# A change to a kernel

A Trainium2 kernel in Tile for eight cores. Each change is traced through the code before it is run; then its result is given, and at the end why.

## The inputs

From the reference program:

~~~python
kernel_name = 'mk_seq_postln_d1_jaxref_r8_343fdb'
_drawn_inputs = setup_float32
def setup_float32(seed: int=0):
    np.random.seed(seed)
    _w = jnp.asarray
    def _L0_attn_setup():
        import jax, jax.numpy as jnp
        import numpy as np
        NUM_HEADS = 16
        HIDDEN = 128
        HEAD_DIM = HIDDEN // NUM_HEADS
        B, L = (2, 256)
        key = jax.random.key(0)
        ks = jax.random.split(key, 5)
        scale = 1.0 / np.sqrt(HIDDEN)
        return {'x': jax.random.normal(ks[0], (B, L, HIDDEN), dtype=jnp.float32), 'Wq': jax.random.normal(ks[1], (HIDDEN, HIDDEN), dtype=jnp.float32) * scale, 'Wk': jax.random.normal(ks[2], (HIDDEN, HIDDEN), dtype=jnp.float32) * scale, 'Wv': jax.random.normal(ks[3], (HIDDEN, HIDDEN), dtype=jnp.float32) * scale, 'Wo': jax.random.normal(ks[4], (HIDDEN, HIDDEN), dtype=jnp.float32) * scale}
    _L0_attn_in = _L0_attn_setup()
    def _L0_ffn_setup():
        import jax, jax.numpy as jnp
        import numpy as np
        B, L, D = (2, 128, 128)
        HID, E, K = (256, 8, 2)
        key = jax.random.key(0)
        ks = jax.random.split(key, 4)
        std = 0.02
        return {'x': jax.random.normal(ks[0], (B, L, D), dtype=jnp.float32), 'router_scale': jnp.ones((D,), dtype=jnp.float32), 'router_w': jax.random.normal(ks[1], (D, E), dtype=jnp.float32) * std, 'gating_w': jax.random.normal(ks[2], (E, 2, HID, D), dtype=jnp.float32) * std, 'linear_w': jax.random.normal(ks[3], (E, HID, D), dtype=jnp.float32) * std, 'per_expert_scale': jnp.ones((E,), dtype=jnp.float32)}
    _L0_ffn_in = _L0_ffn_setup()
    _d = {'L0_attn_x': _L0_attn_in['x'], 'L0_attn_Wq': _L0_attn_in['Wq'], 'L0_attn_Wk': _L0_attn_in['Wk'], 'L0_attn_Wv': _L0_attn_in['Wv'], 'L0_attn_Wo': _L0_attn_in['Wo'], 'L0_ffn_router_scale': _L0_ffn_in['router_scale'], 'L0_ffn_router_w': _L0_ffn_in['router_w'], 'L0_ffn_gating_w': _L0_ffn_in['gating_w'], 'L0_ffn_linear_w': _L0_ffn_in['linear_w'], 'L0_ffn_per_expert_scale': _L0_ffn_in['per_expert_scale']}
    _x0 = _d['L0_attn_x']
    _d['L0_attn_x'] = jax.random.normal(jax.random.fold_in(jax.random.key(0), 1), (1, 2048, 128), dtype=_x0.dtype)
    del _x0
    return _d
def setup_float32(seed=0):
    import zlib
    import numpy as np
    out = dict(_drawn_inputs(seed))
    spreads = {'L0_ffn_router_scale': (1.0, 0.6), 'L0_ffn_per_expert_scale': (1.0, 0.6)}
    factors = {'L0_attn_Wq': 3.459,
     'L0_ffn_router_w': 8.0,
     'L0_ffn_gating_w': 8.0,
     'L0_ffn_linear_w': 8.0}
    for name, (base, spread) in spreads.items():
        noise = np.random.default_rng([zlib.crc32(name.encode()), seed]).standard_normal(out[name].shape)
        drawn = base * np.exp(spread * noise) if base else spread * noise
        out[name] = jnp.asarray(drawn.astype(out[name].dtype))
    for name, factor in factors.items():
        out[name] = (out[name] * factor).astype(out[name].dtype)
    return out
def setup_inputs():
    return {k: jnp.asarray(v).astype(jnp.bfloat16) for k, v in setup_float32(0).items()}
~~~

## The kernel

This version passes the check below.

~~~python
from contextlib import ExitStack
import numpy as np
import ml_dtypes
import concourse.bass as bass
import concourse.tile as tile
from concourse import mybir
from concourse.libnrt import (
    PhysicalAddress,
    get_dma_mask_from_physical,
    logical_to_physical_core_id,
)
BF = mybir.dt.bfloat16
F32 = mybir.dt.float32
F16 = mybir.dt.float16
SCALE = 0.125
ALU = mybir.AluOpType
ACT = mybir.ActivationFunctionType
N = 8
P = 128
E = 8
def input_shard_spec():
    return {"L0_attn_x": (None, ("core_a", "core_b", "hbm"), None)}
def chip_plan(arm):
    node = arm.node_id_4 & 1
    base = arm.logical - arm.logical % N
    me = arm.logical % N
    phys = [logical_to_physical_core_id(base + r, node, trn_type="TRN2") for r in range(N)]
    assert phys[me] % 8 == arm.pa.pnc
    return me, phys
def dst_of(ap, phys, sem):
    pa = PhysicalAddress.from_phys(phys)
    return bass.Dst(ap, rid=pa.rid, pnc=pa.pnc, write_sem=sem)
def bits(mask, n, taken):
    out = 0
    for e in range(16):
        if n and (mask >> e) & 1 and not (taken >> e) & 1:
            out |= 1 << e
            n -= 1
    assert n == 0
    return out
def spread_masks(me, phys):
    taken, masks = 0, {}
    far = [r for r in range(N) if get_dma_mask_from_physical(phys[me], phys[r]) != 0xFFFF]
    for r in far + [r for r in range(N) if r not in far]:
        m = bits(get_dma_mask_from_physical(phys[me], phys[r]), 2, taken)
        taken |= m
        masks[r] = m
    return masks
def const_table():
    i = np.arange(P)
    causal = (i[:, None] % 64 <= np.arange(64)[None, :]).astype(np.float32)
    block = (i[:, None] // 8 == np.arange(16)[None, :]).astype(np.float32)
    block = np.repeat(block[:, :, None], 9, axis=2).reshape(P, 144)
    hm = ((i[:, None] // 8) % 4 == np.arange(4)[None, :]).astype(np.float32)
    iota = np.tile(np.arange(8)[None, :], (P, 2)).astype(np.float32)
    pad = np.zeros((P, 28), np.float32)
    return np.concatenate([causal, block, hm, iota, pad], axis=1).astype(ml_dtypes.bfloat16)
def kernel(tc, ins, outs):
    body(tc, ins, outs)
def body(tc, ins, outs):
    nc = tc.nc
    x = ins["L0_attn_x"][0]
    out = outs[0][0]
    v, s, g, pe = nc.vector, nc.scalar, nc.gpsimd, nc.tensor
    eng = mybir.EngineType
    order = ExitStack()
    order.enter_context(tc.manual_schedule(engines={eng.PE, eng.Pool, eng.SP, eng.DVE, eng.Activation}))
    with (
        tc.tile_pool(name="sb", bufs=1) as sb,
        tc.tile_pool(name="wk", bufs=3) as wk,
        tc.tile_pool(name="pA", bufs=4, space=bass.MemoryType.PSUM) as pA,
        tc.tile_pool(name="pB", bufs=2, space=bass.MemoryType.PSUM) as pB,
        tc.tile_pool(name="pY", bufs=2, space=bass.MemoryType.PSUM) as pY,
    ):
        def bank(name, pool=pA):
            return pool.tile([P, 512], F32, tag="t", name=name)
        def bankh(name, pool=pB, dt=BF):
            return pool.tile([P, 1024], dt, tag="t", name=name)
        cst_d = nc.inline_tensor(const_table(), name="cst")
        cst = sb.tile([P, 256], BF, name="cst")
        xr = sb.tile([P, 2, P], BF, name="xr")
        wst = sb.tile([P, 4, P], BF, name="wst")
        gw = sb.tile([P, E, 2, 2, P], BF, name="gw")
        lw = sb.tile([P, E, 2, P], BF, name="lw")
        rw = sb.tile([P, E], BF, name="rw")
        rs = sb.tile([P, 1], BF, name="rs")
        pes = sb.tile([P, E], BF, name="pes")
        gsrc = ins["L0_ffn_gating_w"][:].rearrange("e t (p c) d -> p (e t) (c d)", c=2)
        lsrc = ins["L0_ffn_linear_w"][:].rearrange("e (p c) d -> p e (c d)", c=2)
        nc.sync.dma_start(out=xr[:].rearrange("p i d -> p (i d)"), in_=x.rearrange("(p i) d -> p (i d)", i=2))
        nc.scalar.dma_start(out=wst[:, 0, :], in_=ins["L0_attn_Wk"][:, :])
        nc.sync.dma_start(out=wst[:, 2, :], in_=ins["L0_attn_Wv"][:, :])
        nc.scalar.dma_start(out=wst[:, 1, :], in_=ins["L0_attn_Wq"][:, :])
        nc.sync.dma_start(out=cst[:], in_=cst_d[:, :])
        nc.sync.dma_start(out=wst[:, 3, :], in_=ins["L0_attn_Wo"][:, :])
        def load_gating(q):
            return nc.sync.dma_start(
                out=gw[:, 2 * q : 2 * q + 2].rearrange("p e t c d -> p (e t) (c d)"), in_=gsrc[:, 4 * q : 4 * q + 4]
            )
        def load_linear(q):
            return nc.sync.dma_start(
                out=lw[:, 4 * q : 4 * q + 4].rearrange("p e c d -> p e (c d)"), in_=lsrc[:, 4 * q : 4 * q + 4]
            )
        def behind(load, ins):
            tc.add_manual_dep(
                load.ins, ins.ins.name, mybir.DependencyInfo(mybir.DependencyClass.Sync, mybir.DependencyReason.DATA),
                reason="the exchange goes ahead of the later loads",
            )
        load_gating(0)
        load_gating(1)
        nc.sync.dma_start(out=rw[:], in_=ins["L0_ffn_router_w"][:, :])
        nc.sync.dma_start(out=rs[:], in_=ins["L0_ffn_router_scale"][:].unsqueeze(1))
        nc.sync.dma_start(out=pes[:], in_=ins["L0_ffn_per_expert_scale"][:].unsqueeze(0).to_broadcast([P, E]))
        load_gating(2)
        load_gating(3)
        causal, block, hmask = cst[:, 0:64], cst[:, 64:208], cst[:, 208:212]
        iota = cst[:, 212:228].rearrange("p (k e) -> p k e", k=2)
        ident = sb.tile([P, P], BF, name="ident")
        ident16 = sb.tile([P, P], F16, name="ident16")
        cenb = sb.tile([P, P], BF, name="cenb")
        cen = sb.tile([P, P], F32, name="cen")
        slots = sb.tile([P, N, 9], F32, name="slots")
        every = sb.tile([P, 2, 4, 256], BF, name="every")
        zero = sb.tile([2, 32], F16, name="zero")
        junk = sb.tile([2, N, 32], F16, name="junk")
        ones = sb.tile([1, P], BF, name="ones")
        one3 = sb.tile([3, P], BF, name="one3")
        epsc = sb.tile([3, 1], BF, name="epsc")
        parts, left = [], float(np.sqrt(np.float64(1e-5) * P))
        for _ in range(3):
            parts.append(float(np.asarray(left, ml_dtypes.bfloat16)))
            left -= parts[-1]
        onec = sb.tile([1, 256], BF, name="onec")
        vext = sb.tile([P, 2, 16, 9], F16, name="vext")
        nhalf = sb.tile([P, 1], F32, name="nhalf")
        neg1 = sb.tile([P, 1], F32, name="neg1")
        g.memset(ident[:], 1.0)
        g.affine_select(ident[:], ident[:], [[-1, P]], ALU.is_equal, 0.0, base=0, channel_multiplier=1)
        g.memset(slots[:], 0.0)
        g.memset(zero[:], 0.0)
        v.memset(onec[:], SCALE)
        v.memset(ones[:], 1.0)
        v.memset(every[:].rearrange("p i a d -> p (i a d)").bitcast(F32), 0.0)
        stack = ExitStack()
        cc = stack.enter_context(tc.collective(replica_groups=[list(range(N))], shared_outs=[slots[:], every[:], junk[:]], sems=3))
        v.memset(neg1[:], float(np.log(SCALE) - 1.0))
        v.tensor_copy(ident16[:], ident[:])
        v.tensor_scalar(cen[:], ident[:], -1.0 / P, None, op0=ALU.add)
        v.tensor_copy(cenb[:], cen[:])
        v.tensor_scalar(cen[:], cen[:], ((1.0 + 1e-6) * P) ** -0.5, None, op0=ALU.mult)
        v.memset(one3[:], 1.0)
        g.memset(vext[:, :, :, 8:9], 1.0)
        g.memset(nhalf[:], -0.5)
        g.memset(epsc[:], 0.0)
        for k in range(3):
            g.affine_select(epsc[:], epsc[:], [[0, 1]], ALU.not_equal, parts[k], base=-k, channel_multiplier=1)
        xT = sb.tile([P, 256], BF, name="xT")
        xTp = sb.tile([P, 2, P], BF, name="xTp")
        wT = sb.tile([P, 3, P], BF, name="wT")
        woT = sb.tile([P, P], F16, name="woT")
        pk = bank("pk")
        pv = bank("pv")
        pq = bank("pq")
        warm = bank("warm")
        def keep_warm(n):
            for _ in range(n):
                pe.matmul(warm[:, 0:128], lhsT=ident[:], rhs=ident[:], start=True, stop=True)
        pe.matmul(pk[:, 0:256], lhsT=ones[:], rhs=onec[:], start=True, stop=False)
        pe.matmul(pq[:, 0:256], lhsT=ones[:], rhs=onec[:], start=True, stop=False)
        keep_warm(11)
        pt = bankh("pt")
        pwk, pwv, pwq = bankh("pwk", pY), bankh("pwv", pY), bankh("pwq")
        for i in range(2):
            pe.transpose(pt[:, i * 128 : i * 128 + 128], xr[:, i, :], ident[:])
        v.tensor_copy(xT[:].rearrange("d (p i) -> d i p", i=2), pt[:, 0:256].rearrange("d (i p) -> d i p", i=2))
        keep_warm(1)
        pe.transpose(pwk[:, 0:128], wst[:, 0, :], ident[:])
        s.mul(wT[:, 0, :], pwk[:, 0:128], SCALE)
        pe.transpose(pwv[:, 0:128], wst[:, 2, :], ident[:])
        v.tensor_copy(wT[:, 2, :], pwv[:, 0:128])
        keep_warm(3)
        for i in range(2):
            pe.matmul(pk[:, i * 128 : i * 128 + 128], lhsT=xT[:, i * 128 : i * 128 + 128], rhs=wT[:, 0, :], start=False, stop=(i == 1))
        ek = wk.tile([P, 256], F32, name="ek")
        s.activation(ek[:], pk[:, 0:256], ACT.Exp, bias=neg1[:], scale=1.0 / SCALE)
        for i in range(2):
            pe.matmul(pv[:, i * 128 : i * 128 + 128], lhsT=xT[:, i * 128 : i * 128 + 128], rhs=wT[:, 2, :], start=True, stop=True)
        v.tensor_copy(vext[:, :, :, 0:8], pv[:, 0:256].rearrange("p (i h e) -> p i h e", i=2, e=8))
        pe.transpose(pwq[:, 0:128], wst[:, 1, :], ident[:])
        s.mul(wT[:, 1, :], pwq[:, 0:128], SCALE)
        phk = sb.tile([P, 2, P], F16, name="phk")
        v.scalar_tensor_tensor(phk[:].rearrange("p i d -> p (i d)"), ek[:], SCALE, pk[:, 0:256], op0=ALU.min, op1=ALU.max)
        keep_warm(5)
        pe.matmul(pq[:, 0:256], lhsT=wT[:, 1, :], rhs=xT[:], start=False, stop=True)
        pe.matmul(warm[:, 256:384], lhsT=wst[:, 3, :], rhs=cenb[:], start=True, stop=True)
        pst = bank("pst", pB)
        ve = vext[:].rearrange("p i h e -> p i (h e)")
        for i in range(2):
            pe.matmul(pst[:, 0:144], lhsT=phk[:, i, :], rhs=ve[:, i], start=(i == 0), stop=(i == 1))
        own = wk.tile([P, 16, 9], F32, name="own")
        mine = sb.tile([P, 9], F32, name="mine")
        v.tensor_tensor(own[:].rearrange("p h e -> p (h e)"), pst[:, 0:144], block, op=ALU.mult)
        eq = wk.tile([P, 256], F32, name="eq")
        s.activation(eq[:], pq[:, 0:256], ACT.Exp, bias=neg1[:], scale=1.0 / SCALE)
        qT = sb.tile([P, 256], F16, name="qT")
        v.scalar_tensor_tensor(qT[:], eq[:], SCALE, pq[:, 0:256], op0=ALU.min, op1=ALU.max)
        made_mine = v.tensor_reduce(mine[:], own[:].rearrange("p h e -> p e h"), mybir.AxisListType.X, ALU.add)
        behind(load_linear(0), made_mine)
        load_linear(1)
        rwf = sb.tile([P, E], F32, name="rwf")
        g.tensor_tensor(rwf[:], rw[:], rs[:].to_broadcast([P, E]), op=ALU.mult)
        for arm in tc.SwitchCoreId([mybir.EngineType.Pool], n=256):
            me, phys = chip_plan(arm)
            masks = spread_masks(me, phys)
            tr = []
            for r in range(N):
                m = masks[r]
                if r > me:
                    tr.append(bass.RemoteDMATransfer(dma_engine_mask=m, srcs=[mine[:]], dsts=[dst_of(slots[:, me, :], phys[r], cc.sems[0].sem)]))
                else:
                    tr.append(bass.RemoteDMATransfer(dma_engine_mask=m, srcs=[zero[:]], dsts=[dst_of(junk[:, me, :], phys[r], cc.sems[0].sem)]))
            cc.remote_dma_fused(tr)
        pkT = bankh("pkT", dt=F16)
        for i in range(2):
            pe.transpose(pkT[:, i * 128 : i * 128 + 128], phk[:, i, :], ident16[:])
        kT = sb.tile([P, 256], F16, name="kT")
        s.copy(kT[:], pkT[:, 0:256])
        s.copy(woT[:], warm[:, 256:384])
        qx = sb.tile([P, 4, 256], F16, name="qx")
        def spread_q(e, i):
            for j in range(4):
                e.tensor_scalar(qx[:, j, i * 128 : i * 128 + 128], qT[:, i * 128 : i * 128 + 128], hmask[:, j : j + 1], None, op0=ALU.mult)
        spread_q(v, 0)
        g.tensor_tensor(
            qx[:, :, 128:256], qT[:, 128:256].unsqueeze(1).to_broadcast([P, 4, P]),
            hmask.unsqueeze(2).to_broadcast([P, 4, P]), op=ALU.mult,
        )
        pre = sb.tile([P, 3, 144], F16, name="pre")
        pss = bank("pss", pB)
        def sum_states():
            for c, (i, n) in enumerate(((0, 64), (0, 128), (1, 64))):
                pe.matmul(pss[:, c * 144 : c * 144 + 144], lhsT=phk[0:n, i, :], rhs=ve[0:n, i], start=True, stop=True)
        def pre_states(lo, n):
            v.tensor_tensor(
                pre[:, lo : lo + n], pss[:, lo * 144 : (lo + n) * 144].rearrange("p (c f) -> p c f", c=n),
                block.unsqueeze(1).to_broadcast([P, n, 144]), op=ALU.mult,
            )
        class T:
            pass
        tl = [T(), T()]
        gT = sb.tile([P, E, 2, 2, P], BF, name="gT")
        pg = [None] * 4
        def turn_gating(k):
            pg[k] = bankh("pg", pY)
            for c in range(8):
                e = 2 * k + c // 4
                pe.transpose(pg[k][:, c * 128 : c * 128 + 128], gw[:, e, c % 4 // 2, c % 2, :], ident[:])
        def copy_gating(k):
            s.copy(gT[:, 2 * k : 2 * k + 2].rearrange("p e t c h -> p (e t c h)"), pg[k][:])
        def load_gelu():
            tiny = sb.tile([1, 1], F32, name="tiny")
            s.activation(tiny[:], gT[0:1, 5, 1, 1, 127:128], ACT.Gelu_apprx_tanh)
        rh = sb.tile([P, 2, E], BF, name="rh")
        wa = sb.tile([P, 2, E], BF, name="wa")
        pesh = sb.tile([P, E], F32, name="pesh")
        def router_weights():
            tl[0].pr = pr = bank("pr", pB)
            pe.matmul(pr[:, 0:8], lhsT=cen[:], rhs=rwf[:], start=True, stop=True)
        def split(dst, lo, k):
            pr = tl[0].pr[:, lo : lo + 8]
            if k == 0:
                v.tensor_copy(dst[:, 0, :], pr)
            else:
                v.tensor_tensor(dst[:, 1, :], pr, dst[:, 0, :], op=ALU.subtract)
        def router_weights2():
            pr = tl[0].pr
            for k in range(2):
                pe.matmul(pr[:, 16:24], lhsT=wst[:, 3, :], rhs=rh[:, k, :], start=(k == 0), stop=(k == 1))
        sm = sb.tile([P, 2, 16, 64], F16, name="sm")
        x1T = sb.tile([P, 2, P], F16, name="x1T")
        x1c = sb.tile([P, 2, E, P], F16, name="x1c")
        comb = sb.tile([P, 2, E], F16, name="comb")
        ps = {}
        wy = []
        def warm_y(n):
            if not wy:
                wy.append(bank("warm_y", pY))
            for _ in range(n):
                pe.matmul(wy[0][:, 0:128], lhsT=ident[:], rhs=ident[:], start=True, stop=True)
        def scores(i, q):
            p_ = ps[i, q] = bank("psc")
            for ch in range(2):
                t0 = i * 128 + ch * 64
                pe.matmul(
                    p_[64 * ch : 64 * ch + 64, 0:256],
                    lhsT=kT[32 * q : 32 * q + 32, t0 : t0 + 64], rhs=qx[32 * q : 32 * q + 32, :, t0 : t0 + 64],
                    start=True, stop=True, tile_position=(32 * q, 64 * ch),
                )
        def mask(i, q):
            p_ = ps[i, q]
            v.tensor_tensor(
                sm[:, i, 4 * q : 4 * q + 4, :], p_[:, 0:256].rearrange("p (j t) -> p j t", j=4),
                causal.unsqueeze(1).to_broadcast([P, 4, 64]), op=ALU.mult,
            )
        def inter(i):
            t = tl[i]
            t.po = bank("po")
            qt = qT[:, i * 128 : i * 128 + 128]
            pe.matmul(t.po[:, 0:144], lhsT=qt, rhs=ext[:], start=True, stop=False)
            if i == 1:
                pe.matmul(t.po[:, 0:144], lhsT=qt, rhs=pre[:, 1, :], start=False, stop=False)
            pe.matmul(
                t.po[64:128, 0:144], lhsT=qT[:, i * 128 + 64 : i * 128 + 128], rhs=pre[:, 2 * i, :],
                start=False, stop=False, tile_position=(0, 64),
            )
        def local(i, lo=0, hi=16):
            t = tl[i]
            for h in range(lo, hi):
                for ch in range(2):
                    a = 64 * ch
                    pe.matmul(
                        t.po[a : a + 64, h * 9 : h * 9 + 9], lhsT=sm[a : a + 64, i, h, :], rhs=vext[a : a + 64, i, h, :],
                        start=False, stop=(h == 15), tile_position=(a, a),
                    )
        def recip(i):
            t = tl[i]
            t.rec = wk.tile([P, 16], F32, name="rec")
            v.reciprocal(t.rec[:].unsqueeze(2), t.po[:, 0:144].rearrange("p (h e) -> p h e", e=9)[:, :, 8:9])
        def divide(i):
            t = tl[i]
            po3 = t.po[:, 0:144].rearrange("p (h e) -> p h e", e=9)
            t.o = wk.tile([P, P], F16, name="o_")
            v.scalar_tensor_tensor(
                t.o[:].rearrange("p (h e) -> p h e", e=8), t.rec[:].unsqueeze(2).to_broadcast([P, 16, 8]), 1e6 / (SCALE * SCALE),
                po3[:, :, 0:8], op0=ALU.min, op1=ALU.mult,
            )
        def turn(i):
            t = tl[i]
            t.poT = bankh("poT", dt=F16)
            pe.transpose(t.poT[:, 0:128], t.o[:], ident16[:])
        def turned(i):
            t = tl[i]
            t.oT = wk.tile([P, P], F16, name="oT")
            v.tensor_copy(t.oT[:].rearrange("d (two p) -> d p two", two=2), t.poT[:, 0:128].rearrange("d (p two) -> d p two", two=2))
        def resid_x(i):
            t = tl[i]
            t.ph = bank("ph")
            pe.matmul(t.ph[:, 0:128], lhsT=xTp[:, i, :], rhs=cenb[:], start=True, stop=False)
            pe.matmul(t.ph[:, 128:129], lhsT=one3[:], rhs=epsc[:], start=False, stop=False)
            for k in range(2):
                pe.matmul(t.ph[:, 136:144], lhsT=xTp[:, i, :], rhs=rh[:, k, :], start=False, stop=False)
        def resid_o(i):
            t = tl[i]
            pe.matmul(t.ph[:, 0:128], lhsT=t.oT[:], rhs=woT[:], start=False, stop=False)
            for k in range(2):
                pe.matmul(t.ph[:, 136:144], lhsT=t.oT[:], rhs=wa[:, k, :], start=False, stop=(k == 1))
        def norm1(i):
            t = tl[i]
            sq = wk.tile([P, P + 1], F32, name="sq")
            t.var = wk.tile([P, 1], F32, name="var")
            s.activation(sq[:], t.ph[:, 0:129], ACT.Square, scale=float(P) ** -0.5, accum_out=t.var[:])
            t.h = wk.tile([P, P], F16, name="h16")
            s.copy(t.h[:], t.ph[:, 0:128])
            t.r = wk.tile([P, 2], F32, name="rr")
            g.tensor_tensor(t.r[:, 0:1], t.var[:], nhalf[:], op=ALU.pow)
            e2 = 1e-11 / (1.0 + 1e-6)
            g.tensor_scalar(t.r[:, 1:2], t.var[:], e2 - 1e-5, e2, op0=ALU.add, op1=ALU.max)
            g.tensor_tensor(t.r[:, 1:2], t.r[:, 1:2], nhalf[:], op=ALU.pow)
        def logits(i):
            t = tl[i]
            t.lg = wk.tile([P, E], F32, name="lg")
            v.tensor_copy(t.lg[:], t.ph[:, 136:144])
            t.top = wk.tile([P, 8], F32, name="top")
            v.max(t.top[:], t.lg[:])
        def norm1b(i):
            t = tl[i]
            t.diag = wk.tile([P, P], F16, name="diag")
            v.tensor_scalar(t.diag[:], ident16[:], t.r[:, 0:1], None, op0=ALU.mult)
        def norm1c(i):
            t = tl[i]
            px = bank("px", pB)
            pe.matmul(px[:, 0:128], lhsT=t.h[:], rhs=t.diag[:], start=True, stop=True)
            s.copy(x1T[:, i, :], px[:, 0:128])
        def route(i):
            t = tl[i]
            ix = wk.tile([P, 8], mybir.dt.uint32, name="ix")
            v.max_index(ix[:], t.top[:], t.lg[:])
            t.ix = ix
            t.mid = wk.tile([P, 1], F32, name="mid")
            v.tensor_scalar(t.mid[:], t.top[:, 0:1], t.top[:, 1:2], -0.5, op0=ALU.add, op1=ALU.mult)
        def chosen(i):
            t = tl[i]
            eq2 = wk.tile([P, 2, E], F32, name="eq2")
            v.tensor_tensor(eq2[:], iota, t.ix[:, 0:2].unsqueeze(2).to_broadcast([P, 2, E]), op=ALU.is_equal)
            t.m = wk.tile([P, E], F32, name="m")
            v.tensor_tensor(t.m[:], eq2[:, 0, :], eq2[:, 1, :], op=ALU.add)
            v.tensor_tensor(t.m[:], t.m[:], pesh[:], op=ALU.mult)
        def route2(i):
            t = tl[i]
            bias = wk.tile([P, 1], F32, name="bias")
            v.tensor_tensor(bias[:], t.mid[:], t.r[:, 1:2], op=ALU.mult)
            t.th = wk.tile([P, E], F32, name="th")
            s.activation(t.th[:], t.lg[:], ACT.Tanh, bias=bias[:], scale=t.r[:, 1:2])
        def weights(i):
            t = tl[i]
            v.scalar_tensor_tensor(comb[:, i, :], t.th[:], 1.0, t.m[:], op0=ALU.add, op1=ALU.mult)
        pcs = {}
        def combine(i, b):
            pc = pcs[i, b] = bank("pc", pB)
            for k in range(4):
                pe.matmul(pc[:, k * 128 : k * 128 + 128], lhsT=comb[:, i, 4 * b + k : 4 * b + k + 1].to_broadcast([P, P]), rhs=ident16[:], start=True, stop=True)
        def combined(i, b):
            pc = pcs[i, b]
            x1b = x1T[:, i, :].unsqueeze(1).to_broadcast([P, 4, P])
            pc3 = pc[:].rearrange("p (k t) -> p k t", k=4)
            if i == 0:
                v.tensor_tensor(x1c[:, i, 4 * b : 4 * b + 4, :], pc3, x1b, op=ALU.mult)
            else:
                cb = wk.tile([P, 4, P], F16, name="cb")
                s.copy(cb[:], pc3)
                g.tensor_tensor(x1c[:, i, 4 * b : 4 * b + 4, :], cb[:], x1b, op=ALU.mult)
        ga = sb.tile([P, 2, 4, 512], BF, name="ga")
        def gate0(i, u):
            p0 = bank("p0")
            for k in range(4):
                pe.matmul(p0[:, k * 128 : k * 128 + 128], lhsT=gT[:, 2 * u + k // 2, 0, k % 2, :], rhs=x1T[:, i, :], start=True, stop=True)
            s.activation(ga[:, i, u, :], p0[:], ACT.Gelu_apprx_tanh)
        p1s, ats = {}, {}
        def gate1(i, u):
            p1 = bank("p1")
            for k in range(4):
                pe.matmul(p1[:, k * 128 : k * 128 + 128], lhsT=gT[:, 2 * u + k // 2, 1, k % 2, :], rhs=x1c[:, i, 2 * u + k // 2, :], start=True, stop=True)
            p1s[i, u] = p1
        def act(i, u):
            at = ats[i, u] = wk.tile([P, 512], BF, name="at")
            v.tensor_tensor(at[:], ga[:, i, u, :], p1s[i, u][:], op=ALU.mult)
        def lin(i, u):
            at = ats[i, u]
            if u == 0:
                tl[i].py = bank("py", pY)
                pe.matmul(tl[i].py[:, 0:128], lhsT=x1T[:, i, :], rhs=ident16[:], start=True, stop=False)
            for k in range(4):
                pe.matmul(tl[i].py[:, 0:128], lhsT=at[:, k * 128 : k * 128 + 128], rhs=lw[:, 2 * u + k // 2, k % 2, :], start=False, stop=(u == 3 and k == 3))
        y = sb.tile([P, 2, P], BF, name="y")
        def norm2(i):
            o = tl[i].py[:, 0:128]
            st = wk.tile([P, 6], F32, name="st")
            v.bn_stats(st[:], o)
            mv = wk.tile([P, 2], F32, name="mv")
            v.bn_aggr(mv[:], st[:])
            rr = wk.tile([P, 1], F32, name="rr2")
            v.tensor_scalar(rr[:], mv[:, 1:2], 1e-5, None, op0=ALU.add)
            g.tensor_tensor(rr[:], rr[:], nhalf[:], op=ALU.pow)
            v.tensor_scalar(y[:, i, :], o, mv[:, 0:1], rr[:], op0=ALU.subtract, op1=ALU.mult)
        def gather(i):
            sem = cc.sems[1 + i]
            for arm in tc.SwitchCoreId([mybir.EngineType.Pool], n=256):
                me, phys = chip_plan(arm)
                m = get_dma_mask_from_physical(phys[me], phys[0])
                tr = []
                for two, half in ((0, 0x0FF0), (1, 0xF00F)):
                    dst = every[64 * (me % 2) : 64 * (me % 2) + 64, i, me // 2, two * 128 : two * 128 + 128]
                    tr.append(bass.RemoteDMATransfer(dma_engine_mask=m & half, srcs=[y[64 * two : 64 * two + 64, i, :]], dsts=[dst_of(dst, phys[0], sem.sem)]))
                cc.remote_dma_fused(tr)
                if me == 0:
                    total = sum(get_dma_mask_from_physical(phys[r], phys[0]).bit_count() for r in range(N))
                    cc.wait_inc(sem, total, acquire=[every[:, i]])
        def store(i):
            dst = out.rearrange("(a b i p two) d -> b i p a (two d)", a=4, b=2, i=2, two=2)
            for b in range(2):
                (nc.sync if b == 0 else nc.scalar).dma_start(out=dst[b, i], in_=every[64 * b : 64 * b + 64, i])
        g.tensor_copy(xTp[:].rearrange("d i (two p) -> d i p two", two=2), xT[:].rearrange("d (i p two) -> d i p two", i=2, two=2))
        g.tensor_scalar(pesh[:], pes[:], 0.5, None, op0=ALU.mult)
        ext = sb.tile([P, 144], F16, name="ext")
        tot = sb.tile([P, 9], F32, name="tot")
        def collect():
            cc.wait_inc(cc.sems[0], 16, acquire=[slots[:], junk[:]])
            v.tensor_reduce(tot[:], slots[:].rearrange("p r e -> p e r"), mybir.AxisListType.X, ALU.add)
            pre_states(0, 1)
            v.tensor_tensor(
                ext[:].rearrange("p (h e) -> p h e", e=9), block.rearrange("p (h e) -> p h e", e=9),
                tot[:].unsqueeze(1).to_broadcast([P, 16, 9]), op=ALU.mult,
            )
        turn_gating(0)
        copy_gating(0)
        sum_states()
        router_weights()
        turn_gating(1)
        copy_gating(1)
        split(rh, 0, 0)
        split(rh, 0, 1)
        for q in range(4):
            scores(0, q)
        turn_gating(2)
        copy_gating(2)
        mask(0, 0)
        mask(0, 1)
        router_weights2()
        mask(0, 2)
        turn_gating(3)
        copy_gating(3)
        load_gelu()
        collect()
        mask(0, 3)
        inter(0)
        local(0, 0, 12)
        scores(1, 0)
        scores(1, 1)
        local(0, 12, 16)
        split(wa, 16, 0)
        split(wa, 16, 1)
        mask(1, 0)
        scores(1, 2)
        warm_y(8)
        recip(0)
        pre_states(1, 2)
        divide(0)
        mask(1, 1)
        turn(0)
        turned(0)
        resid_x(0)
        resid_o(0)
        norm1(0)
        mask(1, 2)
        scores(1, 3)
        inter(1)
        mask(1, 3)
        local(1)
        warm_y(8)
        logits(0)
        norm1b(0)
        recip(1)
        norm1c(0)
        divide(1)
        gate0(0, 0)
        turn(1)
        turned(1)
        resid_x(1)
        resid_o(1)
        norm1(1)
        route(0)
        chosen(0)
        route2(0)
        gate0(0, 1)
        weights(0)
        combine(0, 0)
        combined(0, 0)
        logits(1)
        norm1b(1)
        combine(0, 1)
        norm1c(1)
        combined(0, 1)
        gate1(0, 0)
        gate0(0, 2)
        act(0, 0)
        route(1)
        gate1(0, 1)
        gate0(0, 3)
        chosen(1)
        route2(1)
        act(0, 1)
        weights(1)
        lin(0, 0)
        gate1(0, 2)
        gate0(1, 0)
        combine(1, 0)
        combined(1, 0)
        act(0, 2)
        lin(0, 1)
        gate1(0, 3)
        combine(1, 1)
        combined(1, 1)
        act(0, 3)
        gate0(1, 1)
        lin(0, 2)
        gate0(1, 2)
        gate1(1, 0)
        lin(0, 3)
        act(1, 0)
        gate0(1, 3)
        norm2(0)
        gate1(1, 1)
        lin(1, 0)
        act(1, 1)
        gather(0)
        gate1(1, 2)
        lin(1, 1)
        act(1, 2)
        gate1(1, 3)
        lin(1, 2)
        act(1, 3)
        lin(1, 3)
        norm2(1)
        gather(1)
        order.close()
        stack.close()
        for i in range(2):
            store(i)
~~~

## The check

Each version is built for the chip and then run in the instruction-level simulator with its race detector on. The run must end, and the outputs must be finite and agree with the reference within bounds. A version can fail by a data race, a semaphore race, a deadlock, NaN or inf, wrong values, a read of memory that it has not written, or a refusal by the build. The simulator fills memory that was never written with NaN and refuses most reads of bytes that still belong to an earlier tile. Tile gives a tile its slot at its first write; tiles of one tag take their slots in the order in which the code first writes them, while other ready work may be reordered; a deadlock over slots is found when the kernel is built.

## Change 1, to the kernel above

~~~diff
--- before.py
+++ after.py
@@ -237,11 +237,12 @@
         )
         pre = sb.tile([P, 3, 144], F16, name="pre")
         pss = bank("pss", pB)
+        raw = sb.tile([P, 288], F16, name="raw")
         def sum_states():
             for c, (i, n) in enumerate(((0, 64), (0, 128), (1, 64))):
                 pe.matmul(pss[:, c * 144 : c * 144 + 144], lhsT=phk[0:n, i, :], rhs=ve[0:n, i], start=True, stop=True)
-        def pre_states(lo, n):
-            v.tensor_tensor(
+        def pre_states(e, lo, n):
+            e.tensor_tensor(
                 pre[:, lo : lo + n], pss[:, lo * 144 : (lo + n) * 144].rearrange("p (c f) -> p c f", c=n),
                 block.unsqueeze(1).to_broadcast([P, n, 144]), op=ALU.mult,
             )
@@ -296,23 +297,23 @@
                     lhsT=kT[32 * q : 32 * q + 32, t0 : t0 + 64], rhs=qx[32 * q : 32 * q + 32, :, t0 : t0 + 64],
                     start=True, stop=True, tile_position=(32 * q, 64 * ch),
                 )
-        def mask(i, q):
+        def mask(i, q, e=v):
             p_ = ps[i, q]
-            v.tensor_tensor(
+            e.tensor_tensor(
                 sm[:, i, 4 * q : 4 * q + 4, :], p_[:, 0:256].rearrange("p (j t) -> p j t", j=4),
                 causal.unsqueeze(1).to_broadcast([P, 4, 64]), op=ALU.mult,
             )
-        def inter(i):
+        def before(i):
             t = tl[i]
             t.po = bank("po")
-            qt = qT[:, i * 128 : i * 128 + 128]
-            pe.matmul(t.po[:, 0:144], lhsT=qt, rhs=ext[:], start=True, stop=False)
             if i == 1:
-                pe.matmul(t.po[:, 0:144], lhsT=qt, rhs=pre[:, 1, :], start=False, stop=False)
+                pe.matmul(t.po[:, 0:144], lhsT=qT[:, 128:256], rhs=pre[:, 1, :], start=True, stop=False)
             pe.matmul(
                 t.po[64:128, 0:144], lhsT=qT[:, i * 128 + 64 : i * 128 + 128], rhs=pre[:, 2 * i, :],
-                start=False, stop=False, tile_position=(0, 64),
-            )
+                start=(i == 0), stop=False, tile_position=(0, 64),
+            )
+        def ahead(i):
+            pe.matmul(tl[i].po[:, 0:144], lhsT=qT[:, i * 128 : i * 128 + 128], rhs=ext[:], start=False, stop=True)
         def local(i, lo=0, hi=16):
             t = tl[i]
             for h in range(lo, hi):
@@ -320,7 +321,7 @@
                     a = 64 * ch
                     pe.matmul(
                         t.po[a : a + 64, h * 9 : h * 9 + 9], lhsT=sm[a : a + 64, i, h, :], rhs=vext[a : a + 64, i, h, :],
-                        start=False, stop=(h == 15), tile_position=(a, a),
+                        start=False, stop=False, tile_position=(a, a),
                     )
         def recip(i):
             t = tl[i]
@@ -470,50 +471,58 @@
             for b in range(2):
                 (nc.sync if b == 0 else nc.scalar).dma_start(out=dst[b, i], in_=every[64 * b : 64 * b + 64, i])
         g.tensor_copy(xTp[:].rearrange("d i (two p) -> d i p two", two=2), xT[:].rearrange("d (i p two) -> d i p two", i=2, two=2))
-        g.tensor_scalar(pesh[:], pes[:], 0.5, None, op0=ALU.mult)
         ext = sb.tile([P, 144], F16, name="ext")
         tot = sb.tile([P, 9], F32, name="tot")
         def collect():
             cc.wait_inc(cc.sems[0], 16, acquire=[slots[:], junk[:]])
             v.tensor_reduce(tot[:], slots[:].rearrange("p r e -> p e r"), mybir.AxisListType.X, ALU.add)
-            pre_states(0, 1)
+        def collect2():
             v.tensor_tensor(
                 ext[:].rearrange("p (h e) -> p h e", e=9), block.rearrange("p (h e) -> p h e", e=9),
                 tot[:].unsqueeze(1).to_broadcast([P, 16, 9]), op=ALU.mult,
             )
+        g.tensor_scalar(pesh[:], pes[:], 0.5, None, op0=ALU.mult)
         turn_gating(0)
         copy_gating(0)
         sum_states()
         router_weights()
+        scores(0, 0)
         turn_gating(1)
         copy_gating(1)
+        s.copy(raw[:], pss[:, 144:432])
+        g.tensor_tensor(
+            pre[:, 1:3], raw[:].rearrange("p (c f) -> p c f", c=2), block.unsqueeze(1).to_broadcast([P, 2, 144]), op=ALU.mult
+        )
         split(rh, 0, 0)
         split(rh, 0, 1)
-        for q in range(4):
-            scores(0, q)
+        scores(0, 1)
+        scores(0, 2)
+        scores(0, 3)
         turn_gating(2)
         copy_gating(2)
         mask(0, 0)
+        pre_states(v, 0, 1)
         mask(0, 1)
         router_weights2()
         mask(0, 2)
         turn_gating(3)
         copy_gating(3)
         load_gelu()
+        before(0)
+        scores(1, 0)
+        local(0, 0, 12)
         collect()
         mask(0, 3)
-        inter(0)
-        local(0, 0, 12)
-        scores(1, 0)
+        collect2()
+        local(0, 12, 16)
+        ahead(0)
         scores(1, 1)
-        local(0, 12, 16)
         split(wa, 16, 0)
+        mask(1, 0)
         split(wa, 16, 1)
-        mask(1, 0)
         scores(1, 2)
-        warm_y(8)
         recip(0)
-        pre_states(1, 2)
+        warm_y(4)
         divide(0)
         mask(1, 1)
         turn(0)
@@ -521,14 +530,15 @@
         resid_x(0)
         resid_o(0)
         norm1(0)
-        mask(1, 2)
+        mask(1, 2, v)
         scores(1, 3)
-        inter(1)
+        before(1)
+        ahead(1)
         mask(1, 3)
         local(1)
-        warm_y(8)
         logits(0)
         norm1b(0)
+        warm_y(8)
         recip(1)
         norm1c(0)
         divide(1)
~~~

### Trace

1. Hunks, in order.
   - New SBUF tile `raw`, [128, 288] F16 (576 bytes a partition). `pre_states` takes an engine.
   - `mask` takes an engine, default `v`.
   - `inter` splits into `before` (opens `po`, pool pA, adds `pre` terms) and `ahead` (adds `ext`, `stop=True`).
   - `local` drops its `stop`.
   - The `pesh` line moves below two tile declarations. `collect` loses `pre_states(0, 1)`, and `collect2` builds `ext`.
   - Schedule: `scores(0, 0)` moves earlier. `pre[:, 1:3]` is now made by a ScalarE copy of `pss[:, 144:432]` and a GpSimd multiply. `before(0)`, `scores(1, 0)` and `local(0, 0, 12)` go ahead of `collect()`. `warm_y` calls move.

2. `raw`: is the copy legal, and are the bytes written first? `sum_states` writes `pss` at c = 0, 1, 2, columns 0:144, 144:288 and 288:432. The ScalarE copy takes columns 144:432, 288 of them, the width of `raw`. GpSimd then reads `raw` and `block`, both SBUF, so the ban on GpSimd touching PSUM is respected. The view "p (c f) -> p c f" with c=2 gives f=144, matching `pre[:, 1:3]`. `pre[:, 0]` comes from `pre_states(v, 0, 1)`, columns 0:144. All three rows of `pre` have a writer.

3. Are the `pre` rows made before use? `before(0)` reads `pre[:, 0, :]`; the DVE write sits between `mask(0, 0)` and `mask(0, 1)`, traced earlier. `before(1)` reads rows 1 and 2, written by the GpSimd multiply traced much earlier. Tile adds the cross-engine waits. On Pool, the multiply stands ahead of `cc.wait_inc` in `collect`, so it does not wait on the exchange.

4. ScalarE and VectorE both read the `pss` bank. Could they collide? Tile orders same-bank pairs of two engines within a tensor, so the copy and `pre_states` are separated. `pss` is complete before both: its three matmuls precede them.

5. Slots of pA, four buffers, first-write order: `pk`, `pv`, `pq`, `warm`, then psc(0,0), psc(0,1), psc(0,2), psc(0,3), po(0), psc(1,0), psc(1,1), psc(1,2), ph(0), psc(1,3), po(1).
   - po(0) needs a score bank back. `mask(0, 0)` is the only reader of psc(0,0), and it depends on nothing after `before(0)` on PE.
   - psc(1,0) needs psc(0,1), freed at `mask(0, 1)`; psc(1,1) needs psc(0,2), freed at `mask(0, 2)`.
   - psc(1,2) needs psc(0,3), freed at `mask(0, 3)`, which follows the reduction of `slots` on DVE; that waits only for the exchange, issued earlier from Pool.
   - ph(0) needs psc(1,0), freed by `mask(1, 0)`, before `recip(0)`. psc(1,3) and po(1) follow `mask(1, 1)`, `divide(0)` and `mask(1, 2)`.
   No cycle appears. In pB, `pss` and `pr` hold both slots until poT; `pss` ends at `pre_states(v, 0, 1)`, ahead of `turn(0)`.

6. Order of `ext`: `collect` reduces into `tot`, `mask(0, 3)` runs, `collect2` writes `ext`, and `ahead(0)` reads it. `recip(0)` comes after `ahead(0)`, so it gets the full sum in order. `local(0, 12, 16)` needs `mask(0, 3)`, which is traced before it.

7. Accumulation for i = 1. The opening is `pe.matmul(t.po[:, 0:144], lhsT=qT[:, 128:256], rhs=pre[:, 1, :], start=True, stop=False)`. It covers 128 partitions, so all four quadrants have their bits cleared, then set on columns 0:144. The 64:128 matmul, `ahead(1)` and `local(1)` all add. `ahead(1)` carries `stop=True` with more matmuls after it; the Trainium skill's PSUM page says last_mm has no observable effect on the chip. Nothing is lost for this tile.

8. Accumulation for i = 0. The first branch is skipped, and the only opening matmul is `t.po[64:128, 0:144]` with `start=(i == 0)`. Which bits does it clear? By the skill's PSUM page the zero region is the bank times the 32-partition quadrants the matmul writes, so quadrants 2 and 3, partitions 64 to 127. What clears quadrants 0 and 1? In the parent it was the full-height `rhs=ext[:], start=True`. That matmul is now `ahead(0)` with `start=False`, and it comes last.

9. The first write to partitions 0:64 of po(0) is therefore `local(0, 0, 12)`, h=0, ch=0: a=0, `t.po[0:64, 0:9]`, `start=False`. Its bits are those left by the bank's previous user. In the slot order of step 5 that is a score bank, psc(0,0) when the earliest freed is taken. `scores` wrote `p_[0:64, 0:256]` with `start=True`, which sets the bits of columns 0:256 in quadrants 0 and 1. Columns 0:144 are all inside. So h=0 adds to old scores in columns 0:9, a middle trip h=6 does so in columns 54:63, and h=15 in columns 135:144. `ahead(0)` adds on top.

10. Could another bank escape this? The other three score banks are written the same way, columns 0:256 on both halves. `pk`, `pv`, `pq` and `warm` were all handed on to the scores before po(0). No intervening matmul clears the lower half, and VectorE's reads change no bits. Every choice leaves stale sums.

11. What follows from the stale sums: `recip(0)` takes column 8 of each head as the denominator, and `divide(0)` takes the other eight. For partitions 0:64 of i = 0, both contain a raw score of another head and token pair. The scores are products of positive feature maps, finite, so no NaN is forced. The output rows for a quarter of the core's tokens are attention over corrupted sums, passed through the residual, norm and expert choice. The error is of the size of the score entries, not rounding.

12. Does it show as values, or as a refused read? The addition happens inside PSUM under the bits, and the later readers see bytes written by po's own matmuls. A check on the accumulate itself, treating it as a read of the earlier tile, is possible; the printed lines do not settle it.

13. Remaining places. `mask(1, 2, v)` is unchanged in effect. `warm_y(4)` still first-writes its pY tile after the last `pg`. The moved `pesh` line precedes `chosen(0)`. SBUF growth is 576 bytes, small.

14. Weighing: one fault, certain on every schedule. The lower half of po(0) is never opened with a start, so it sums onto old scores. Forecast: the run ends and the values are wrong; less likely the simulator refuses the accumulate as stale data.

Verdict before the run: it gives wrong values (chance of passing: 10 in 100).

### Result

The version read memory that it had not written, or went out of bounds.

~~~text
concourse.bass_interp.WorkerFailure: Worker process crashed during simulation: 2 (exit code 1), 4 (exit code 1)
Worker 2 raised RuntimeError: Attempt to read data for psum tensor po_599 (id: 21) accessed memory that's potentially conflicting with
- psc_545 (line 76, id: 14)
(The other workers' errors are in this exception's `raised`, and on stderr.)
~~~

## Trying a fix

Steps 8 and 9 found it: po_599 is `po` of i = 0, psc_545 an earlier score bank, and the refused read is the accumulate that step 12 left open. Partitions 0:64 need an opening start, supplied by their first matmul, h = 0 and ch = 0.

~~~diff
--- before.py
+++ after.py
@@ -322,5 +322,5 @@
                     pe.matmul(
                         t.po[a : a + 64, h * 9 : h * 9 + 9], lhsT=sm[a : a + 64, i, h, :], rhs=vext[a : a + 64, i, h, :],
-                        start=False, stop=False, tile_position=(a, a),
+                        start=(i == 0 and h == 0 and ch == 0), stop=False, tile_position=(a, a),
                     )
         def recip(i):
~~~

The new start clears the bits of the bank in partitions 0:64 only, so the sixteen heads overwrite old scores there and `ahead(0)` adds to columns 0:144, all written by then. Partitions 64:128 keep the sum that `before(0)` opened. No tile or matmul is added. What remains is a start beside an open upper half, and `ahead(1)` carrying a stop before `local(1)`; neither should hurt. Chance of passing: 87 in 100.

The patched version stopped with an error in the simulator.

~~~text
concourse.bass_interp.WorkerFailure: Worker process crashed during simulation: 1 (exit code 1), 2 (exit code 1), 3 (exit code 1), 4 (exit code 1), 5 (exit code 1), 6 (exit code 1), 8 (exit code 1)
Worker 1 raised RuntimeError: I-690: start=False matmul into po_685 outside an open accumulation group in that PSUM bank (none started, already stopped, or the data belongs to another group): missing start=True?
(The other workers' errors are in this exception's `raised`, and on stderr.)
~~~

### A second try, on top of the first

The first fault is gone: no read of an earlier tile is reported, and the error names another tile. po_685, numbered after po_599, is likely `po` of i = 1; the first fault hid this one. I-690 is a `start=False` matmul outside an open group. For i = 1 the order is `before(1)`, which starts, `ahead(1)` with `stop=True` on columns 0:144 of all partitions, then `local(1)` with `start=False`. The change moved the stop from `local` at h = 15 to `ahead`, yet only i = 0 runs `ahead` last. Step 7 saw this order and took it as harmless, which the simulator does not. The stop has to stand at each tile's last matmuls: `ahead(0)`, and for i = 1 the two matmuls at h = 15, as before the change. The schedule can stay.

~~~diff
--- before.py
+++ after.py
@@ -314,5 +314,5 @@
             )
         def ahead(i):
-            pe.matmul(tl[i].po[:, 0:144], lhsT=qT[:, i * 128 : i * 128 + 128], rhs=ext[:], start=False, stop=True)
+            pe.matmul(tl[i].po[:, 0:144], lhsT=qT[:, i * 128 : i * 128 + 128], rhs=ext[:], start=False, stop=(i == 0))
         def local(i, lo=0, hi=16):
             t = tl[i]
@@ -322,5 +322,5 @@
                     pe.matmul(
                         t.po[a : a + 64, h * 9 : h * 9 + 9], lhsT=sm[a : a + 64, i, h, :], rhs=vext[a : a + 64, i, h, :],
-                        start=(i == 0 and h == 0 and ch == 0), stop=False, tile_position=(a, a),
+                        start=(i == 0 and h == 0 and ch == 0), stop=(i == 1 and h == 15), tile_position=(a, a),
                     )
         def recip(i):
~~~

Tile i = 1 now stays open from `before(1)` until h = 15 of `local(1)`, where the parent also stopped it. Tile i = 0 stays open until `ahead(0)`, its last matmul. Only flags change, so slots, order and sums stay as they were. The risk left is a later fault that both errors hid, such as a race around the moved `pre` rows or the exchange; the trace shows none. Chance of passing: 91 in 100.

The patched version passed the check.

The run confirms both patches together: the lower half of `po` for i = 0 gets its start, and no stop comes before `local(1)`; no chip run was made. It cures the fault with flags alone and gives up no part of the new schedule. The second try's "has to stand at each tile's last matmuls" says more than the second message shows: that message forbids an accumulating matmul behind a stop, and no run here tried a `po` group without any stop.

## Why change 1 failed

Two rules decide. The check refuses most reads of an earlier tile's bytes, this accumulate among them, and by the skill's PSUM page a start clears bits only in the quadrants that its matmul writes, and a matmul without one adds where the bit is set. Before the change, `inter` opened `po` at full height with `ext`.

The second rule is the simulator's own, shown by the second message: in this kernel a `start=False` matmul is refused when its group in the bank has already been stopped on the partitions that it writes. Before the change the stop stood at `h == 15` in `local`, behind everything in `inter`.

The two faults differ on a chip. By the PSUM page the first would add old scores silently and give wrong values. The second would do nothing there, since the stop flag has no observable effect. So the first patch mends the sums, and the second only satisfies the simulator.

The trace in hindsight. Steps 8 to 10 reached the first fault. Step 12 went wrong with "the printed lines do not settle it". For partitions 0:64 no matmul of `po` had written before the first add, so that add is itself the read of another tile's bytes. The check "refuses most reads of bytes that still belong to an earlier tile", and step 9 had already found the bits set with a score tile as the owner. Step 14 then ranked wrong values above a refusal that is met earlier; wrong values are the chip's outcome, not this check's.

Step 7 saw the stop of `ahead(1)` ahead of `local(1)` and closed with "Nothing is lost for this tile". Its ground is a fact of the chip, and the simulator is stricter. Step 14's "one fault" was therefore one short, and the first try's forecast, "neither should hurt", repeated that judgement.

Two smaller slips change no conclusion. Step 3 gives the place ahead of `cc.wait_inc` as the reason why the Pool multiply does not wait on the exchange; that call declares a coming count and holds no engine, and this core's later accesses of `slots` and `junk` wait for it, which the multiply does not touch. Step 5 begins its first-write order with `pk`, `pv`, `pq`, `warm`, the order of the `bank` calls; the first writes come as `pk`, `pq`, `warm`, `pv`. As the four fill the four slots before any score, the rest of the list stands. The columns of step 9 hold on recount.

To carry over. When matmuls of an accumulation group are reordered, check that the first write to every quadrant of the tile carries a start. Where it does not, and the bank held another tile whose matmuls left the bits of those columns set, the first accumulate already reads that tile's bytes, so this check refuses it before any values are compared. Check too that no accumulating matmul follows the group's stop on the same partitions: the chip ignores that flag, but the simulator does not.
